# Activation quantisation's clip and rescale steps moved onto VectorE in PSUM, with a re-spaced ScalarE, GpSimd and TensorE schedule around it

A Trainium2 kernel in raw Bass, reviewed for correctness before it was run.

## The reference

~~~python
import numpy as np
import jax
import jax.numpy as jnp
def _softmax(x, axis=-1):
    return jax.nn.softmax(x, axis=axis)
def _gelu(x):
    return jax.nn.gelu(x, approximate=True)
def _silu(x):
    return jax.nn.silu(x)
def _sigmoid(x):
    return jax.nn.sigmoid(x)
def _layernorm(x, axis=-1, eps=1e-05):
    m = jnp.mean(x, axis=axis, keepdims=True)
    v = jnp.var(x, axis=axis, keepdims=True)
    return (x - m) / jnp.sqrt(v + eps)
def _scatter_add(tgt, idx, src, axis=0):
    return tgt.at[idx].add(src)
def _segment_sum(src, seg, n):
    return jax.ops.segment_sum(src, seg, n)
kernel_name = 'mk_prb_d1_jaxref_r8_250adb'
def setup_inputs(seed: int=0):
    np.random.seed(seed)
    _w = jnp.asarray
    def _L0_attn_setup():
        import jax, jax.numpy as jnp
        import numpy as np
        D_MODEL = 128
        D_STATE = 16
        D_CONV = 4
        EXPAND = 2
        D_INNER = EXPAND * D_MODEL
        DT_RANK = (D_MODEL + 15) // 16
        BATCH = 2
        SEQLEN = 128
        def _causal_conv_silu(x, w, b):
            k = w.shape[-1]
            y = jax.lax.conv_general_dilated(x, w, window_strides=(1,), padding=[(k - 1, 0)], dimension_numbers=('NCH', 'OIH', 'NCH'), feature_group_count=x.shape[1])
            return jax.nn.silu(y + b[None, :, None])
        def _ssm_scan(dA, dBx):
            def op(e1, e2):
                a1, b1 = e1
                a2, b2 = e2
                return (a1 * a2, a2 * b1 + b2)
            return jax.lax.associative_scan(op, (dA, dBx), axis=2)[1]
        def _mamba_dir(xz, conv_w, conv_b, xproj_w, dtproj_w, dt_bias, A_log, Dp):
            d_inner = xz.shape[1] // 2
            x, z = (xz[:, :d_inner], xz[:, d_inner:])
            u = _causal_conv_silu(x, conv_w, conv_b)
            x_dbl = jnp.einsum('bdl,kd->bkl', u, xproj_w)
            n = A_log.shape[1]
            r = dtproj_w.shape[1]
            delta = jnp.einsum('dr,brl->bdl', dtproj_w, x_dbl[:, :r])
            Bm = x_dbl[:, r:r + n]
            Cm = x_dbl[:, r + n:]
            delta = jax.nn.softplus(delta + dt_bias[None, :, None])
            A = -jnp.exp(A_log)
            dA = jnp.exp(jnp.einsum('bdl,dn->bdln', delta, A))
            dBx = jnp.einsum('bdl,bnl,bdl->bdln', delta, Bm, u)
            h = _ssm_scan(dA, dBx)
            y = jnp.einsum('bdln,bnl->bdl', h, Cm)
            y = y + Dp[None, :, None] * u
            return y * jax.nn.silu(z)
        key = jax.random.key(seed)
        ks = jax.random.split(key, 16)
        s_in = 1.0 / np.sqrt(D_MODEL)
        s_x = 1.0 / np.sqrt(D_INNER)
        dt_std = DT_RANK ** (-0.5)
        def dt_bias_init(k):
            dt = jnp.exp(jax.random.uniform(k, (D_INNER,)) * (np.log(0.1) - np.log(0.001)) + np.log(0.001))
            dt = jnp.clip(dt, 0.0001, None)
            return dt + jnp.log(-jnp.expm1(-dt))
        A_log = jnp.log(jnp.tile(jnp.arange(1, D_STATE + 1, dtype=jnp.float32)[None, :], (D_INNER, 1)))
        inp = {'hidden_states': jax.random.normal(ks[0], (BATCH, SEQLEN, D_MODEL), jnp.float32), 'in_proj_w': jax.random.normal(ks[1], (2 * D_INNER, D_MODEL), jnp.float32) * s_in, 'conv_w': jax.random.normal(ks[2], (D_INNER, 1, D_CONV), jnp.float32) * 0.3, 'conv_bias': jnp.zeros((D_INNER,), jnp.float32), 'x_proj_w': jax.random.normal(ks[3], (DT_RANK + 2 * D_STATE, D_INNER), jnp.float32) * s_x, 'dt_proj_w': jax.random.uniform(ks[4], (D_INNER, DT_RANK), jnp.float32, -dt_std, dt_std), 'dt_proj_bias': dt_bias_init(ks[5]), 'A_log': A_log, 'D_skip': jnp.ones((D_INNER,), jnp.float32), 'convb_w': jax.random.normal(ks[6], (D_INNER, 1, D_CONV), jnp.float32) * 0.3, 'convb_bias': jnp.zeros((D_INNER,), jnp.float32), 'x_proj_b_w': jax.random.normal(ks[7], (DT_RANK + 2 * D_STATE, D_INNER), jnp.float32) * s_x, 'dt_proj_b_w': jax.random.uniform(ks[8], (D_INNER, DT_RANK), jnp.float32, -dt_std, dt_std), 'dt_proj_b_bias': dt_bias_init(ks[9]), 'A_b_log': A_log, 'D_b_skip': jnp.ones((D_INNER,), jnp.float32), 'out_proj_w': jax.random.normal(ks[10], (D_MODEL, D_INNER), jnp.float32) * s_x}
        return inp
    _L0_attn_in = _L0_attn_setup()
    def _L0_ffn_setup():
        import jax, jax.numpy as jnp
        import numpy as np
        IN_FEATURES = 128
        ACT_BITS = 4
        def _hadamard(size: int) -> np.ndarray:
            h = np.array([[1.0]], dtype=np.float64)
            while h.shape[0] < size:
                h = np.block([[h, h], [h, -h]])
            return (h / np.sqrt(size)).astype(np.float32)
        def _quantize_activations(x, bits=ACT_BITS):
            pos = 2 ** (bits - 1) - 1
            neg = 2 ** (bits - 1)
            scale = jnp.clip(jnp.max(jnp.abs(jax.lax.stop_gradient(x)), axis=-1, keepdims=True), 1e-05) / pos
            q = jnp.clip(jnp.round(x / scale), -neg, pos) * scale
            return x + jax.lax.stop_gradient(q - x)
        def _ternary_quantize_ste(w):
            scale = jnp.clip(jnp.mean(jnp.abs(jax.lax.stop_gradient(w)), axis=1, keepdims=True), 1e-05)
            n = w / scale
            tern = jnp.where(n > 0.5, 1.0, jnp.where(n < -0.5, -1.0, 0.0))
            q = tern * scale
            return w + jax.lax.stop_gradient(q - w)
        key = jax.random.key(seed)
        k1, k2 = jax.random.split(key)
        x = jax.random.normal(k1, (8, 1024, IN_FEATURES), dtype=jnp.float32)
        bound = 1.0 / np.sqrt(IN_FEATURES)
        weight = jax.random.uniform(k2, (128, IN_FEATURES), dtype=jnp.float32, minval=-bound, maxval=bound)
        return {'x': x, 'weight': weight}
    _L0_ffn_in = _L0_ffn_setup()
    _d = {'L0_attn_hidden_states': _L0_attn_in['hidden_states'], 'L0_attn_in_proj_w': _L0_attn_in['in_proj_w'], 'L0_attn_conv_w': _L0_attn_in['conv_w'], 'L0_attn_conv_bias': _L0_attn_in['conv_bias'], 'L0_attn_x_proj_w': _L0_attn_in['x_proj_w'], 'L0_attn_dt_proj_w': _L0_attn_in['dt_proj_w'], 'L0_attn_dt_proj_bias': _L0_attn_in['dt_proj_bias'], 'L0_attn_A_log': _L0_attn_in['A_log'], 'L0_attn_D_skip': _L0_attn_in['D_skip'], 'L0_attn_convb_w': _L0_attn_in['convb_w'], 'L0_attn_convb_bias': _L0_attn_in['convb_bias'], 'L0_attn_x_proj_b_w': _L0_attn_in['x_proj_b_w'], 'L0_attn_dt_proj_b_w': _L0_attn_in['dt_proj_b_w'], 'L0_attn_dt_proj_b_bias': _L0_attn_in['dt_proj_b_bias'], 'L0_attn_A_b_log': _L0_attn_in['A_b_log'], 'L0_attn_D_b_skip': _L0_attn_in['D_b_skip'], 'L0_attn_out_proj_w': _L0_attn_in['out_proj_w'], 'L0_ffn_weight': _L0_ffn_in['weight']}
    _x0 = _d['L0_attn_hidden_states']
    _d['L0_attn_hidden_states'] = jax.random.normal(jax.random.fold_in(jax.random.key(seed), 1), (8, 512, 128), dtype=_x0.dtype)
    del _x0
    return _d
def reference(L0_attn_hidden_states, L0_attn_in_proj_w, L0_attn_conv_w, L0_attn_conv_bias, L0_attn_x_proj_w, L0_attn_dt_proj_w, L0_attn_dt_proj_bias, L0_attn_A_log, L0_attn_D_skip, L0_attn_convb_w, L0_attn_convb_bias, L0_attn_x_proj_b_w, L0_attn_dt_proj_b_w, L0_attn_dt_proj_b_bias, L0_attn_A_b_log, L0_attn_D_b_skip, L0_attn_out_proj_w, L0_ffn_weight):
    def _L0_attn_ref(hidden_states, in_proj_w, conv_w, conv_bias, x_proj_w, dt_proj_w, dt_proj_bias, A_log, D_skip, convb_w, convb_bias, x_proj_b_w, dt_proj_b_w, dt_proj_b_bias, A_b_log, D_b_skip, out_proj_w):
        import jax, jax.numpy as jnp
        import numpy as np
        D_MODEL = 128
        D_STATE = 16
        D_CONV = 4
        EXPAND = 2
        D_INNER = EXPAND * D_MODEL
        DT_RANK = (D_MODEL + 15) // 16
        BATCH = 2
        SEQLEN = 128
        def _causal_conv_silu(x, w, b):
            k = w.shape[-1]
            y = jax.lax.conv_general_dilated(x, w, window_strides=(1,), padding=[(k - 1, 0)], dimension_numbers=('NCH', 'OIH', 'NCH'), feature_group_count=x.shape[1])
            return jax.nn.silu(y + b[None, :, None])
        def _ssm_scan(dA, dBx):
            def op(e1, e2):
                a1, b1 = e1
                a2, b2 = e2
                return (a1 * a2, a2 * b1 + b2)
            return jax.lax.associative_scan(op, (dA, dBx), axis=2)[1]
        def _mamba_dir(xz, conv_w, conv_b, xproj_w, dtproj_w, dt_bias, A_log, Dp):
            d_inner = xz.shape[1] // 2
            x, z = (xz[:, :d_inner], xz[:, d_inner:])
            u = _causal_conv_silu(x, conv_w, conv_b)
            x_dbl = jnp.einsum('bdl,kd->bkl', u, xproj_w)
            n = A_log.shape[1]
            r = dtproj_w.shape[1]
            delta = jnp.einsum('dr,brl->bdl', dtproj_w, x_dbl[:, :r])
            Bm = x_dbl[:, r:r + n]
            Cm = x_dbl[:, r + n:]
            delta = jax.nn.softplus(delta + dt_bias[None, :, None])
            A = -jnp.exp(A_log)
            dA = jnp.exp(jnp.einsum('bdl,dn->bdln', delta, A))
            dBx = jnp.einsum('bdl,bnl,bdl->bdln', delta, Bm, u)
            h = _ssm_scan(dA, dBx)
            y = jnp.einsum('bdln,bnl->bdl', h, Cm)
            y = y + Dp[None, :, None] * u
            return y * jax.nn.silu(z)
        xz = jnp.einsum('ed,bld->bel', in_proj_w, hidden_states)
        out_f = _mamba_dir(xz, conv_w, conv_bias, x_proj_w, dt_proj_w, dt_proj_bias, A_log, D_skip)
        out_b = _mamba_dir(xz[:, :, ::-1], convb_w, convb_bias, x_proj_b_w, dt_proj_b_w, dt_proj_b_bias, A_b_log, D_b_skip)[:, :, ::-1]
        return jnp.einsum('bdl,od->blo', out_f + out_b, out_proj_w)
    def _L0_ffn_ref(x, weight):
        import jax, jax.numpy as jnp
        import numpy as np
        IN_FEATURES = 128
        ACT_BITS = 4
        def _hadamard(size: int) -> np.ndarray:
            h = np.array([[1.0]], dtype=np.float64)
            while h.shape[0] < size:
                h = np.block([[h, h], [h, -h]])
            return (h / np.sqrt(size)).astype(np.float32)
        def _quantize_activations(x, bits=ACT_BITS):
            pos = 2 ** (bits - 1) - 1
            neg = 2 ** (bits - 1)
            scale = jnp.clip(jnp.max(jnp.abs(jax.lax.stop_gradient(x)), axis=-1, keepdims=True), 1e-05) / pos
            q = jnp.clip(jnp.round(x / scale), -neg, pos) * scale
            return x + jax.lax.stop_gradient(q - x)
        def _ternary_quantize_ste(w):
            scale = jnp.clip(jnp.mean(jnp.abs(jax.lax.stop_gradient(w)), axis=1, keepdims=True), 1e-05)
            n = w / scale
            tern = jnp.where(n > 0.5, 1.0, jnp.where(n < -0.5, -1.0, 0.0))
            q = tern * scale
            return w + jax.lax.stop_gradient(q - w)
        H = jnp.asarray(_hadamard(IN_FEATURES))
        xh = x @ H
        xq = _quantize_activations(xh)
        wq = _ternary_quantize_ste(weight)
        return jnp.einsum('bsi,oi->bso', xq, wq)
    x = L0_attn_hidden_states
    xn = _layernorm(x, axis=-1)
    x = x + _L0_attn_ref(xn, L0_attn_in_proj_w, L0_attn_conv_w, L0_attn_conv_bias, L0_attn_x_proj_w, L0_attn_dt_proj_w, L0_attn_dt_proj_bias, L0_attn_A_log, L0_attn_D_skip, L0_attn_convb_w, L0_attn_convb_bias, L0_attn_x_proj_b_w, L0_attn_dt_proj_b_w, L0_attn_dt_proj_b_bias, L0_attn_A_b_log, L0_attn_D_b_skip, L0_attn_out_proj_w) + _L0_ffn_ref(xn, L0_ffn_weight)
    return x
_drawn_inputs = setup_inputs
def setup_inputs(seed=0):
    import zlib
    import numpy as np
    out = dict(_drawn_inputs(seed))
    spreads = {'L0_attn_conv_bias': (0.0, 0.1),
     'L0_attn_D_skip': (1.0, 0.6),
     'L0_attn_convb_bias': (0.0, 0.1),
     'L0_attn_D_b_skip': (1.0, 0.6)}
    factors = {'L0_attn_x_proj_w': 7.299,
     'L0_attn_dt_proj_w': 8.0,
     'L0_attn_dt_proj_bias': 8.0,
     'L0_attn_A_log': 8.0,
     'L0_attn_x_proj_b_w': 7.792,
     'L0_attn_dt_proj_b_w': 8.0,
     'L0_attn_dt_proj_b_bias': 8.0,
     'L0_attn_A_b_log': 8.0,
     'L0_ffn_weight': 4.382}
    for name, (base, spread) in spreads.items():
        noise = np.random.default_rng([zlib.crc32(name.encode()), seed]).standard_normal(out[name].shape)
        drawn = base * np.exp(spread * noise) if base else spread * noise
        out[name] = jnp.asarray(drawn.astype(out[name].dtype))
    for name, factor in factors.items():
        out[name] = (out[name] * factor).astype(out[name].dtype)
    return out
~~~

## The kernel before

This version passed the check below.

Parts that the change does not touch are left out, as marked.

~~~python
from contextlib import ExitStack
import numpy as np
import concourse.bass as bass
from concourse import mybir
F32 = mybir.dt.float32
ALU = mybir.AluOpType
ACT = mybir.ActivationFunctionType
AX = mybir.AxisListType
P = 128
NB, L, DM = 8, 512, 128
DI, NS, DR, TAPS = 256, 16, 8, 4
NH = DI // P
CB = 32
NJ = P // CB
NR = P // CB
NQ = NS // NR
SLOTS = NH * NQ
PER_B = 2 * SLOTS
NC = L // P
PAD = TAPS - 1
LN_EPS, Q_FLOOR, Q_POS, Q_NEG = 1e-5, 1e-5, 7.0, 8.0
ROUND = 12582912.0
DMA = 16
XC = 64
RING = 4
ACT_R = (0, 1, 2)
POOL_R = 3
NX = NQ - 1
def build(nc, x, win_t, wz_t, conv_w, cols, xproj_t, dt_t, a_log, wout_t, ffn_w, had, ident_d, sum_sel_d, spread_d, out):
    ctx = ExitStack()
    with ctx:
        def sb(name, shape):
            return ctx.enter_context(nc.sbuf_tensor(name, shape, F32))
        def ps(name, shape):
            return ctx.enter_context(nc.psum_tensor(name, shape, F32))
        def sem(name):
            return ctx.enter_context(nc.semaphore(name))
# ... lines 38 to 88 left out
        d_scr = [nc.dram_tensor(f"d_scr{d}", [NH, P, L], F32, kind="Internal").ap() for d in range(2)]
        bc_scr = [nc.dram_tensor(f"bc_scr{d}", [2 * NS, L], F32, kind="Internal").ap() for d in range(2)]
# ... lines 91 to 98 left out
        fwt_read = sem("fwt_read")
        weights_ready = sem("weights_ready")
        x_loaded = sem("x_loaded")
        xres_loaded = sem("xres_loaded")
        stats_ready = sem("stats_ready")
        ln_step = sem("ln_step")
        rstd_guess = sem("rstd_guess")
        xn_ready = sem("xn_ready")
        xnt_filled = sem("xnt_filled")
        xnt_ready = sem("xnt_ready")
        kept_ready = sem("kept_ready")
        had_filled = sem("had_filled")
        amax_ready = sem("amax_ready")
        q_step = sem("q_step")
        qinv_ready = sem("qinv_ready")
        had_read = sem("had_read")
        xq_ready = sem("xq_ready")
        xqt_filled = sem("xqt_filled")
        xqt_ready = sem("xqt_ready")
        z_filled = sem("z_filled")
        z_tanh = sem("z_tanh")
        gate_ready = sem("gate_ready")
        conv_filled = sem("conv_filled")
        u_step = sem("u_step")
        u_sig = sem("u_sig")
        u_ready = sem("u_ready")
        xdbl_filled = sem("xdbl_filled")
        xdbl_ready = sem("xdbl_ready")
        bt_filled = sem("bt_filled")
        bt_ready = sem("bt_ready")
        dt_filled = sem("dt_filled")
# ... lines 130 to 135 left out
        dut_filled = sem("dut_filled")
        dut_ready = sem("dut_ready")
        bc_stored = sem("bc_stored")
        b_loaded = [sem(f"b_loaded{d}") for d in range(2)]
# ... lines 140 to 157 left out
        def batches(eng, body):
# ... lines 159 to 161 left out
            body(NB - 1)
        def first(b):
            return isinstance(b, int) and b == 0
        def last(b):
            return isinstance(b, int) and b == NB - 1
        @block.sync
        def _(sp):
# ... lines 169 to 201 left out
            for d in range(2):
                sp.dma_start(conv_wt[d][:, :, :], conv_w[d:d + 1].broadcast_to([P, TAPS, DI])).then_inc(conv_loaded, DMA)
            sp.dma_start(wz[:, :], wz_t).then_inc(w_loaded, DMA)
            sp.dma_start(col[:, :, :, :], cols).then_inc(w_loaded, DMA)
# ... lines 206 to 215 left out
            def body(b):
                if not last(b):
                    load_x(b + 1)
                spread(1, 2 * b + 1)
                if not last(b):
                    spread(0, 2 * b + 2)
                if not first(b):
                    store_out(b - 1)
                load_res(b)
            batches(sp, body)
            store_out(NB - 1)
            sp.wait_ge(out_stored, DMA * NB)
        W_LOADS = 7 + 4
        WIN = hst[0][:, 0, 0:DI]
        fw = t_log[:, 0, 0:DM]
        ft = t_log[:, 0, DM:2 * DM]
        @block.scalar
        def _(act):
            act.dma_start(WIN, win_t).then_inc(conv_loaded, DMA)
            act.dma_start(fw, ffn_w).then_inc(conv_loaded, DMA)
            act.dma_start(ident[:, :], ident_d).then_inc(conv_loaded, DMA)
            def log_var(b):
                act.wait_ge(ln_step, 14 * b + 8)
                nc.scalar.activation(rstd[:, :], var[:, :], ACT.Ln).then_inc(rstd_guess, 1)
            def guess_rstd(b):
                act.wait_ge(rstd_guess, 2 * b + 1)
                nc.scalar.activation(rstd[:, :], rstd[:, :], ACT.Exp, scale=-0.5).then_inc(rstd_guess, 1)
            def normalize(b):
                act.wait_ge(ln_step, 14 * b + 14)
                wait(act, xqt_filled, b - 1)
                for c in range(NC):
                    ins = nc.scalar.activation(xn[:, c, :], x_ln[:, c, :], ACT.Identity, bias=shift[:, c:c + 1], scale=rstd[:, c:c + 1])
                ins.then_inc(xn_ready, 1)
            def keep_xnt(b):
                act.wait_ge(xnt_filled, b + 1)
                wait(act, conv_filled, 4 * b)
                wait(act, z_filled, 2 * b)
                nc.scalar.activation(xnt[:, PAD:PAD + L], pb[:, 0, :], ACT.Copy).then_inc(xnt_ready, 1)
            def keep_longer(b):
                act.wait_ge(xnt_ready, b + 1)
                wait(act, had_filled, b)
                nc.scalar.activation(xnt_kept[:, :], xnt[:, PAD:PAD + L], ACT.Copy).then_inc(kept_ready, 1)
            def keep_xqt(b):
                act.wait_ge(xqt_filled, b + 1)
                nc.scalar.activation(xqt[:, :], pb[:, 0, :], ACT.Copy).then_inc(xqt_ready, 1)
            def u_sigmoid(d, V, h):
                act.wait_ge(conv_filled, 2 * V + h + 1)
                wait(act, delta_ready, V)
                nc.scalar.activation(t_exp[:, h, :], pb[:, 1 - h, :], ACT.Tanh, bias=half_bias[:, d, h:h + 1], scale=0.5).then_inc(u_step, 1)
                act.wait_ge(u_step, 2 * V + h + 1)
                nc.scalar.activation(t_exp[:, h, :], t_exp[:, h, :], ACT.Copy, bias=0.5, scale=0.5).then_inc(u_sig, 1)
            def keep_xdbl(d, V):
                act.wait_ge(xdbl_filled, V + 1)
                wait(act, dt_filled, 2 * V - 2)
                wait(act, bc_stored, DMA * V - DMA)
                nc.scalar.activation(xdbl[d][0:XC, :], pb[0:XC, 1, :], ACT.Copy).then_inc(xdbl_ready, 1)
            def keep_bt(d, V):
                act.wait_ge(bt_filled, V + 1)
                wait(act, bm_pool, NX * (V - 1))
                nc.scalar.activation(b_t[d][:, :, :], pb[:, 0, 0:NC * NS].rearrange("p (c n) -> p c n", c=NC), ACT.Copy).then_inc(bt_ready, 1)
            def softplus_in(d, V):
                wait(act, u_ready, 2 * V + 2)
                wait(act, delta_stored, DMA * V)
# ... lines 279 to 283 left out
            def softplus_log(V):
# ... lines 285 to 291 left out
                nc.scalar.activation(t_log[:, :, :], pb[:, :, :], ACT.Ln).then_inc(log_ready, 1)
            def keep_dut(d, V, n):
                act.wait_ge(dut_filled, 2 * V + n + 1)
                wait(act, bm_pool, NX * (V - 1))
                nc.scalar.activation(du_t[d][:, 2 * n:2 * n + 2, :, :],
                                     pb[:, 1 - n, :].rearrange("p (c j e) -> p c j e", c=2, j=NH * NJ), ACT.Copy).then_inc(dut_ready, 1)
            def z_sigmoid(b):
                wait(act, y_read, 2 * b)
                for h in range(NH):
                    act.wait_ge(z_filled, 2 * b + h + 1)
                    nc.scalar.activation(gate[:, h, :], pb[:, h, :], ACT.Tanh, scale=0.5).then_inc(z_tanh, 1)
            def inputs_t(d, U, q, c):
                if c % 2 == 0:
                    act.wait_ge(dut_ready, 2 * U + c // 2 + 1)
                if c == 0:
                    act.wait_ge(bt_ready, U + 1)
                    wait(act, t_filled, 2 * (SLOTS * U + (4 if q == 3 else -2 if q == 1 else 0)))
                for r in ACT_R:
                    n = NR * q + r
# ... lines 311 to 313 left out
            def decays(b, d, s, p):
                S = PER_B * b + SLOTS * d + s
# ... lines 316 to 323 left out
            nc.scalar.activation(neg_a[:, :, :, :, :], neg_a[:, :, :, :, :], ACT.Exp).then_inc(a_exp, 1)
            log_var(0)
            guess_rstd(0)
            normalize(0)
            keep_xnt(0)
            act.wait_ge(weights_ready, 3)
            u_sigmoid(0, 0, 0)
            u_sigmoid(0, 0, 1)
            keep_xdbl(0, 0)
            keep_bt(0, 0)
            softplus_in(0, 0)
            softplus_log(0)
            keep_dut(0, 0, 0)
            keep_dut(0, 0, 1)
            inputs_t(0, 0, 1, 0)
            inputs_t(0, 0, 1, 1)
            def unit(b, d):
                U = 2 * b + d
                V, e = U + 1, 1 - d
                nxt = d == 0 or not last(b)
                def next_inputs(s, half):
                    if s == 7 and nxt:
                        inputs_t(e, V, 1, half)
                    if s == 0:
                        inputs_t(d, U, 1, 2 + half)
                    if s in (1, 2):
                        inputs_t(d, U, 2, 2 * (s - 1) + half)
                    if (s, half) in ((3, 1), (4, 0), (4, 1), (5, 0)):
                        inputs_t(d, U, 3, 2 * s + half - 7)
                for s in range(SLOTS):
                    decays(b, d, s, 0)
                    if s == 7 and d == 1 and nxt:
                        keep_dut(e, V, 1)
                    next_inputs(s, 0)
                    if s == 0 and nxt:
                        u_sigmoid(e, V, 0)
                    if s == 2 and nxt:
                        keep_bt(e, V)
                    if s == 3 and nxt:
                        softplus_log(V)
                        if d == 0 and not last(b):
                            log_var(b + 1)
                            guess_rstd(b + 1)
                    if s == 5 and d == 0:
                        z_sigmoid(b)
                    if s == 6 and d == 0:
                        if not last(b):
                            keep_xnt(b + 1)
                        keep_dut(e, V, 0)
                    decays(b, d, s, 1)
                    next_inputs(s, 1)
                    if s == 0 and nxt:
                        u_sigmoid(e, V, 1)
                    if s == 1:
                        if nxt:
                            keep_xdbl(e, V)
                        if d == 0 and not first(b):
                            keep_xqt(b - 1)
                    if s == 2 and nxt:
                        softplus_in(e, V)
                    if s == 4 and d == 0:
                        keep_longer(b)
                        if not last(b):
                            normalize(b + 1)
                    if s == 6 and nxt:
                        keep_dut(e, V, 1 - d)
            def body(b):
                unit(b, 0)
                unit(b, 1)
            batches(act, body)
            keep_xqt(NB - 1)
        @block.vector
        def _(dve):
            def statistics(b):
                dve.wait_ge(x_loaded, DMA * (b + 1))
                wait(dve, xn_ready, b)
                for c in range(NC):
                    ins = nc.vector.bn_stats(stats[:, c, :], x_ln[:, c, :])
                ins.then_inc(stats_ready, 1)
            def token_max(b):
                dve.wait_ge(had_filled, b + 1)
                wait(dve, xq_ready, b)
                xh = pb[:, 0, :].rearrange("p (c i) -> p c i", c=NC)
                nc.vector.tensor_reduce(amax[:, :], xh, AX.X, ALU.max, apply_absolute_value=True).then_inc(amax_ready, 1)
            def quantize(b):
                dve.wait_ge(q_step, 2 * b + 1)
                nc.vector.reciprocal(qinv[:, :], qscale[:, :]).then_inc(qinv_ready, 1)
                dve.wait_ge(qinv_ready, b + 1)
                wait(dve, xqt_filled, b)
                for c in range(NC):
                    ins = nc.vector.tensor_scalar(xq[:, c, :], pb[:, 0, P * c:P * (c + 1)], qinv[:, c:c + 1], ROUND, ALU.mult, ALU.add)
                ins.then_inc(had_read, 1)
            def gates(b, h):
                dve.wait_ge(z_tanh, 2 * b + h + 1)
                nc.vector.scalar_tensor_tensor(gate[:, h, :], gate[:, h, :], 1.0, pb[:, h, :], ALU.add, ALU.mult).then_inc(gate_ready, 1)
            def make_u(d, V, h):
                dve.wait_ge(u_sig, 2 * V + h + 1)
                wait(dve, sum_done, SLOTS * (V - 2) + NH)
                nc.vector.scalar_tensor_tensor(u[d][:, h, :], pb[:, 1 - h, :], col[:, d, 0, h:h + 1], t_exp[:, h, :], ALU.add, ALU.mult).then_inc(u_ready, 1)
            def log1p(V):
                dve.wait_ge(log_ready, V + 1)
                nc.vector.scalar_tensor_tensor(pb[:, :, :], pb[:, :, :], 1.0, t_log[:, :, :], ALU.subtract, ALU.subtract).then_inc(cor_step, 1)
                dve.wait_ge(cor_step, 2 * V + 1)
                nc.vector.scalar_tensor_tensor(pb[:, :, :], pb[:, :, :], 0.0, t_exp[:, :, :], ALU.max, ALU.subtract).then_inc(cor_step, 1)
            def delta(V):
                dve.wait_ge(cor_step, 2 * V + 2)
                nc.vector.tensor_tensor(t_pos[:, :, :], t_pos[:, :, :], pb[:, :, :], ALU.subtract).then_inc(delta_ready, 1)
            def times_b(b, d, s, p):
                S = PER_B * b + SLOTS * d + s
                two = slice(2 * p, 2 * p + 2)
                if s == 0 and p == 0:
                    dve.wait_ge(b_loaded[d], DMA * NR * (b + 1))
                dve.wait_ge(t_filled, 2 * S + p + 1)
                nc.vector.tensor_tensor(b_ps[:, two, :], b_ps[:, two, :], b_rep[d][:, :].unsqueeze(1).broadcast_to([P, 2, L]), ALU.mult).then_inc(b_scaled, 1)
            def scan(b, d, s, p):
                S = PER_B * b + SLOTS * d + s
                two = slice(2 * p, 2 * p + 2)
                if s < NH:
                    times_b(b, d, s, p)
                    dve.wait_ge(b_scaled, 2 * NH * (2 * b + d) + 2 * s + p + 1)
                else:
                    dve.wait_ge(t_filled, 2 * S + p + 1)
                dve.wait_ge(decay_done, 2 * S + p + 1)
                if p == 0:
                    wait(dve, sum_done, S - RING + 1)
                nc.vector.tensor_tensor_scan(hst[s % RING][:, two, :].rearrange("p j l -> p (j l)"),
                                             da[s % 2][:, two, :].rearrange("p j l -> p (j l)"),
                                             b_ps[:, two, :].rearrange("p j l -> p (j l)"),
                                             0.0, ALU.mult, ALU.add).then_inc(scan_done, 1)
            def gate_y(b, h):
                dve.wait_ge(sum_done, PER_B * (b + 1) - NH + h + 1)
                dve.wait_ge(gate_ready, 2 * b + 2)
                nc.vector.tensor_tensor(y_gated[:, h, :], y[:, h, :], gate[:, h, :], ALU.mult).then_inc(y_read, 1)
            def add_residual(b, at):
                dve.wait_ge(out_filled, b + 1)
                dve.wait_ge(xres_loaded, DMA * (b + 1))
                nc.vector.tensor_tensor(x_res[:, :, :], at.rearrange("p (c o) -> p c o", c=NC), x_res[:, :, :], ALU.add).then_inc(out_ready, 1)
            statistics(0)
            for n in range(2):
                nc.vector.memset(da[n][:, :, 0:1], 0.0).then_inc(zeroed, 1)
            dve.wait_ge(conv_loaded, DMA * 5)
            for d in range(2):
                nc.vector.tensor_tensor(conv_wt[d][:, :, :], conv_wt[d][:, :, :], hst[0][:, 0:1, 0:DI].broadcast_to([P, TAPS, DI]), ALU.mult).then_inc(weights_ready, 1)
            dve.wait_ge(w_loaded, DMA * W_LOADS)
            nc.vector.tensor_scalar(half_bias[:, :, :], col[:, :, 0, :], 0.5, None, ALU.mult).then_inc(weights_ready, 1)
            for d in range(2):
                for h in range(NH):
                    nc.vector.tensor_scalar(skip[:, d, h, :], ident[:, :], col[:, d, 2, h:h + 1], None, ALU.mult).then_inc(set_step, 1)
            nc.vector.tensor_scalar(wout[:, :, :], wout[:, :, :], 0.5, None, ALU.mult).then_inc(weights_ready, 1)
            dve.wait_ge(a_exp, 1)
            nc.vector.tensor_scalar(neg_a[:, :, :, :, :], neg_a[:, :, :, :, :], -1.0, None, ALU.mult).then_inc(weights_ready, 1)
            nc.vector.tensor_reduce(fcol[:, 0:1], fw, AX.X, ALU.add, apply_absolute_value=True).then_inc(set_step, 1)
            dve.wait_ge(set_step, 5)
            nc.vector.tensor_scalar(fcol[:, 1:2], fcol[:, 0:1], 1.0 / DM, Q_FLOOR, ALU.mult, ALU.max).then_inc(set_step, 1)
            dve.wait_ge(set_step, 6)
            nc.vector.tensor_scalar(fcol[:, 2:3], fcol[:, 1:2], 0.5, None, ALU.mult).then_inc(set_step, 1)
            nc.vector.tensor_scalar(fcol[:, 3:4], fcol[:, 1:2], -0.5, None, ALU.mult).then_inc(set_step, 1)
            dve.wait_ge(set_step, 8)
            nc.vector.tensor_scalar(ft, fw, fcol[:, 3:4], None, ALU.is_lt).then_inc(set_step, 1)
            dve.wait_ge(set_step, 9)
            nc.vector.scalar_tensor_tensor(ft, fw, fcol[:, 2:3], ft, ALU.is_gt, ALU.subtract).then_inc(set_step, 1)
            dve.wait_ge(set_step, 10)
            nc.vector.tensor_scalar(ft, ft, fcol[:, 1:2], None, ALU.mult).then_inc(fw_ready, 1)
            dve.wait_ge(fwt_filled, 1)
            nc.vector.tensor_copy(wq_t[:, :], pb[:, 1, 0:DM]).then_inc(fwt_read, 1)
            make_u(0, 0, 0)
            make_u(0, 0, 1)
            log1p(0)
            delta(0)
            def unit(b, d):
                U = 2 * b + d
# ... lines 495 to 532 left out
        def _(pool):
            def states_times_c(b, d, s, p):
                S = PER_B * b + SLOTS * d + s
                q, h = divmod(s, NH)
                pool.wait_ge(scan_done, 2 * S + p + 1)
                if s == 0 and p == 0:
                    pool.wait_ge(c_loaded[d], DMA * NR * (b + 1))
                two = slice(2 * p, 2 * p + 2)
                nc.gpsimd.tensor_tensor(hst[s % RING][:, two, :], hst[s % RING][:, two, :], c_rep[d][:, q:q + 1, :].broadcast_to([P, 2, L]), ALU.mult).then_inc(prod_done, 1)
            def inputs_free(U, q):
                pool.wait_ge(dut_ready, 2 * U + 2)
                pool.wait_ge(bt_ready, U + 1)
                wait(pool, t_filled, 2 * (SLOTS * U + (4 if q == 3 else -2 if q == 1 else 0)))
            def inputs_t(d, q):
                n = NR * q + POOL_R
                by_c = b_t[d][:, :, n:n + 1].unsqueeze(3).broadcast_to([P, NC, NH * NJ, CB])
                nc.gpsimd.tensor_tensor(dbx_t[(NX * d + q - 1) % 2][:, :, :, POOL_R, :], du_t[d][:, :, :, :], by_c, ALU.mult).then_inc(bm_pool, 1)
            def make_du(d, V):
                pool.wait_ge(delta_ready, V + 1)
                pool.wait_ge(u_ready, 2 * V + 2)
                wait(pool, dut_filled, 2 * V)
                nc.gpsimd.tensor_tensor(du[:, :, :], t_pos[:, :, :], u[d][:, :, :], ALU.mult).then_inc(du_ready, 1)
            def moments(b):
                pool.wait_ge(stats_ready, b + 1)
                nc.gpsimd.tensor_tensor(msum[:, :], stats[:, :, 1], stats[:, :, 4], ALU.add).then_inc(ln_step, 1)
                nc.gpsimd.tensor_tensor(mdiff[:, :], stats[:, :, 1], stats[:, :, 4], ALU.subtract).then_inc(ln_step, 1)
                nc.gpsimd.tensor_tensor(var[:, :], stats[:, :, 2], stats[:, :, 5], ALU.add).then_inc(ln_step, 1)
                pool.wait_ge(ln_step, 14 * b + 3)
                nc.gpsimd.tensor_tensor(mdiff[:, :], mdiff[:, :], mdiff[:, :], ALU.mult).then_inc(ln_step, 1)
                nc.gpsimd.tensor_scalar(var[:, :], var[:, :], 1.0 / DM, LN_EPS, ALU.mult, ALU.add).then_inc(ln_step, 1)
                nc.gpsimd.tensor_scalar(msum[:, :], msum[:, :], -0.5, None, ALU.mult).then_inc(ln_step, 1)
                pool.wait_ge(ln_step, 14 * b + 4)
                nc.gpsimd.tensor_tensor(mdiff[:, :], mdiff[:, :], const[:, 0, :], ALU.mult).then_inc(ln_step, 1)
                pool.wait_ge(ln_step, 14 * b + 7)
                nc.gpsimd.tensor_tensor(var[:, :], var[:, :], mdiff[:, :], ALU.add).then_inc(ln_step, 1)
            def refine(b):
                pool.wait_ge(rstd_guess, 2 * b + 2)
                nc.gpsimd.tensor_tensor(shift[:, :], rstd[:, :], rstd[:, :], ALU.mult).then_inc(ln_step, 1)
                nc.gpsimd.tensor_tensor(var[:, :], var[:, :], const[:, 2, :], ALU.mult).then_inc(ln_step, 1)
                pool.wait_ge(ln_step, 14 * b + 10)
                nc.gpsimd.tensor_tensor(shift[:, :], shift[:, :], var[:, :], ALU.mult).then_inc(ln_step, 1)
                pool.wait_ge(ln_step, 14 * b + 11)
                nc.gpsimd.tensor_tensor(shift[:, :], const[:, 1, :], shift[:, :], ALU.subtract).then_inc(ln_step, 1)
                pool.wait_ge(ln_step, 14 * b + 12)
                nc.gpsimd.tensor_tensor(rstd[:, :], rstd[:, :], shift[:, :], ALU.mult).then_inc(ln_step, 1)
                pool.wait_ge(ln_step, 14 * b + 13)
                nc.gpsimd.tensor_tensor(shift[:, :], msum[:, :], rstd[:, :], ALU.mult).then_inc(ln_step, 1)
            def max_known(b):
                pool.wait_ge(amax_ready, b + 1)
            def scales(b):
                nc.gpsimd.tensor_scalar(qscale[:, :], amax[:, :], Q_FLOOR, 1.0 / Q_POS, ALU.max, ALU.mult).then_inc(q_step, 1)
            def had_free(b):
                pool.wait_ge(had_read, b + 1)
            def clip(b):
                nc.gpsimd.tensor_scalar(xq[:, :, :], xq[:, :, :], ROUND, Q_POS, ALU.subtract, ALU.min).then_inc(q_step, 1)
            def clipped(b):
                pool.wait_ge(q_step, 2 * b + 2)
            def rescale(b):
                for c in range(NC):
                    ins = nc.gpsimd.tensor_scalar(xq[:, c, :], xq[:, c, :], -Q_NEG, qscale[:, c:c + 1], ALU.max, ALU.mult)
                ins.then_inc(xq_ready, 1)
            for n, value in enumerate((0.25, 1.5, 0.5)):
                nc.gpsimd.memset(const[:, n, :], value).then_inc(const_ready, 1)
            pool.wait_ge(const_ready, 3)
            for d in range(2):
                nc.gpsimd.memset(xproj[d][:, :, :], 0.0).then_inc(zeroed, 1)
                nc.gpsimd.memset(dtw[d][:, :], 0.0).then_inc(zeroed, 1)
            for d in range(2):
                nc.gpsimd.memset(xnt[:, d * (PAD + L):d * (PAD + L) + PAD], 0.0).then_inc(zeroed, 1)
            moments(0)
            refine(0)
            make_du(0, 0)
            inputs_free(0, 1)
            inputs_t(0, 1)
            def unit(b, d):
                U = 2 * b + d
                V, e = U + 1, 1 - d
                nxt = d == 0 or not last(b)
                for s in range(SLOTS):
                    if s == 7 and d == 1:
                        had_free(b)
                    states_times_c(b, d, s, 0)
                    if s == 1:
                        inputs_free(U, 2)
                        inputs_t(d, 2)
                    if s == 3:
                        inputs_free(U, 3)
                        inputs_t(d, 3)
                    if s == 4 and nxt:
                        make_du(e, V)
                    if s == 7 and nxt:
                        inputs_free(V, 1)
                        inputs_t(e, 1)
                    if s == 7 and d == 1:
                        clip(b)
                        clipped(b)
                    if s == 5 and d == 1:
                        max_known(b)
                    states_times_c(b, d, s, 1)
                    if s == 5 and d == 1:
                        scales(b)
                    if s == 7 and d == 1:
                        rescale(b)
                    if d == 0 and not last(b):
                        if s == 1:
                            moments(b + 1)
                        if s == 3:
                            refine(b + 1)
            def body(b):
                unit(b, 0)
                unit(b, 1)
            batches(pool, body)
        @block.tensor
        def _(pe):
            mm = nc.tensor.matmul
            tr = nc.tensor.transpose
            def conv(d, V, h, taps, free, count):
                wait(pe, free, count)
                for k in taps:
                    end = 2 * PAD + L - k
                    window = xnt[:, end - 1:end - 1 - L:-1] if d else xnt[:, k:k + L]
                    ins = mm(pb[:, 1 - h, :], conv_wt[d][:, k, P * h:P * (h + 1)], window, start=k == 0, stop=k == TAPS - 1)
                if TAPS - 1 in taps:
                    ins.then_inc(conv_filled, 1)
            def x_proj(d, V):
# ... lines 658 to 667 left out
            def steps(d, h, free, count):
                pe.wait_ge(free, count)
                mm(pb[:, h, :], dtw[d][0:XC, P * h:P * (h + 1)], xdbl[d][0:XC, :], start=True, stop=True).then_inc(dt_filled, 1)
            def du_transposed(V, n, free, count):
                pe.wait_ge(du_ready, V + 1)
                wait(pe, free, count)
                for c in (2 * n, 2 * n + 1):
                    for h in range(NH):
                        at = DI * (c - 2 * n) + P * h
                        ins = tr(pb[:, 1 - n, at:at + P], du[:, h, P * c:P * (c + 1)], ident[:, :])
                ins.then_inc(dut_filled, 1)
            def transpose_xn(b, free, count):
# ... lines 680 to 690 left out
            def transpose_xq(b, free, count):
                pe.wait_ge(xq_ready, b + 1)
                pe.wait_ge(free, count)
                for c in range(NC):
                    ins = tr(pb[:, 0, P * c:P * (c + 1)], xq[:, c, :], ident[:, :])
                ins.then_inc(xqt_filled, 1)
            def z_proj(b, h, free, count):
                pe.wait_ge(xnt_ready, b + 1)
                pe.wait_ge(free, count)
                mm(pb[:, h, :], wz[:, P * h:P * (h + 1)], xnt[:, PAD:PAD + L], start=True, stop=True).then_inc(z_filled, 1)
# ... lines 701 to 711 left out
            def inputs(b, d, s, p):
                S = PER_B * b + SLOTS * d + s
# ... lines 714 to 728 left out
            def sum_states(b, d, s):
                S = PER_B * b + SLOTS * d + s
# ... lines 731 to 748 left out
            pe.wait_ge(weights_ready, 5)
            pe.wait_ge(xnt_ready, 1)
            conv(0, 0, 0, range(TAPS), fwt_read, 1)
            conv(0, 0, 1, range(TAPS), xnt_ready, 1)
# ... lines 753 to 762 left out
            def unit(b, d):
                U = 2 * b + d
                V, e = U + 1, 1 - d
                nxt = d == 0 or not last(b)
                def next_inputs(s, p):
                    if s < SLOTS - 1:
                        inputs(b, d, s + 1, p)
                    elif nxt:
                        inputs(b + d, e, 0, p)
                for s in range(SLOTS):
                    next_inputs(s, 0)
                    if s == 1 and nxt:
                        if d == 0 and not first(b):
                            b_transposed(e, V, xqt_ready, b)
                        else:
                            b_transposed(e, V, u_ready, 2 * V + 2)
                        steps(e, 1, xdbl_ready, V + 1)
                    if s == 4:
                        if d == 0:
                            z_proj(b, 0, delta_ready, V + 1)
                            z_proj(b, 1, delta_ready, V + 1)
                        elif nxt:
                            hadamard(b, delta_ready, V + 1)
                        else:
                            hadamard(b, dut_ready, 2 * U + 2)
                    if s == 5 and d == 1 and not first(b):
                        project(b - 1, (2, 3), xqt_ready, b)
                    if s == 6:
                        if d == 0 and last(b):
                            du_transposed(V, 1, gate_ready, 2 * b + 1)
                        elif d == 0:
                            du_transposed(V, 1, xnt_ready, b + 2)
                        elif nxt:
                            du_transposed(V, 0, out_ready, b)
                    if s == 7 and not last(b):
                        if d == 0:
                            conv(d, U + 2, 1, range(TAPS), dut_ready, 2 * V + 2)
                        else:
                            conv(d, U + 2, 0, range(TAPS), dut_ready, 2 * V + 1)
                    next_inputs(s, 1)
                    if s == 0:
                        if nxt:
                            x_proj(e, V)
                        if d == 0 and not first(b):
                            transpose_xq(b - 1, u_ready, 2 * V + 2)
                    if s == 1 and nxt:
                        steps(e, 0, bt_ready, V + 1)
                    if s == 4 and d == 1 and not first(b):
                        if nxt:
                            project(b - 1, (0, 1), delta_ready, V + 1)
                        else:
                            project(b - 1, (0, 1), dut_ready, 2 * U + 1)
                    if s == 5 and d == 0:
                        if not last(b):
                            transpose_xn(b + 1, gate_ready, 2 * b + 1)
                        du_transposed(V, 0, gate_ready, 2 * b + 2)
                    if s == 6 and nxt:
                        if d == 1:
                            du_transposed(V, 1, had_read, b + 1)
                        elif not last(b):
                            pe.wait_ge(xnt_ready, b + 2)
                            conv(d, U + 2, 0, range(TAPS), dut_ready, 2 * V + 1)
                    if s == 7 and d == 1 and not last(b):
                        conv(d, U + 2, 1, range(TAPS), dut_ready, 2 * V + 2)
                    if s > 0:
                        sum_states(b, d, s - 1)
                    elif d == 1:
                        sum_states(b, 0, SLOTS - 1)
                    elif not first(b):
                        sum_states(b - 1, 1, SLOTS - 1)
            def body(b):
                unit(b, 0)
                unit(b, 1)
            batches(pe, body)
            transpose_xq(NB - 1, had_read, NB)
            sum_states(NB - 1, 1, SLOTS - 1)
            project(NB - 1, range(NC), out_ready, NB - 1)
def constants():
    had = np.array([[1.0]])
    while had.shape[0] < DM:
        had = np.block([[had, had], [had, -had]])
    had = (had / np.sqrt(DM)).astype(np.float32)
    ident = np.eye(P, dtype=np.float32)
    sum_sel = np.tile(np.eye(CB, dtype=np.float32), (NR, 1))
    return had, ident, sum_sel, np.ascontiguousarray(np.tile(sum_sel.T, (NJ, 1)))
def kernel(**inputs):
    import concourse.bacc as bacc
    from concourse.bass_utils import run_bass_kernel_spmd
    v = {k.replace("L0_attn_", ""): np.asarray(a) for k, a in inputs.items()}
    sides = [("conv_w", "conv_bias", "x_proj_w", "dt_proj_w", "dt_proj_bias", "A_log", "D_skip"),
# ... lines 853 to 871 left out
    args = [nc.dram_tensor(k, a.shape, F32, kind="ExternalInput").ap() for k, a in arrays.items()]
    out = nc.dram_tensor("out", [NB, L, DM], F32, kind="ExternalOutput").ap()
# ... lines 874 to 877 left out
~~~

## The change

The clip and rescale steps of the 4-bit activation quantiser leave GpSimd. VectorE now runs all three steps, in place in PSUM bank 0 until the last one writes `xq`, so one semaphore `xq_ready` both publishes `xq` and frees the bank. ScalarE's evacuations and `inputs_t` chunks are spread so that each half slot carries about the same extra work. The convolutions, `refine` and `normalize` move to match, and a wait in `normalize` that program order already covers is dropped.

~~~diff
--- before.py
+++ after.py
@@ -110,9 +110,9 @@
         had_filled = sem("had_filled")
         amax_ready = sem("amax_ready")
         q_step = sem("q_step")
         qinv_ready = sem("qinv_ready")
-        had_read = sem("had_read")
+        xq_step = sem("xq_step")
         xq_ready = sem("xq_ready")
         xqt_filled = sem("xqt_filled")
         xqt_ready = sem("xqt_ready")
         z_filled = sem("z_filled")
@@ -241,9 +241,8 @@
                 act.wait_ge(rstd_guess, 2 * b + 1)
                 nc.scalar.activation(rstd[:, :], rstd[:, :], ACT.Exp, scale=-0.5).then_inc(rstd_guess, 1)
             def normalize(b):
                 act.wait_ge(ln_step, 14 * b + 14)
-                wait(act, xqt_filled, b - 1)
                 for c in range(NC):
                     ins = nc.scalar.activation(xn[:, c, :], x_ln[:, c, :], ACT.Identity, bias=shift[:, c:c + 1], scale=rstd[:, c:c + 1])
                 ins.then_inc(xn_ready, 1)
             def keep_xnt(b):
@@ -335,59 +334,63 @@
             softplus_log(0)
             keep_dut(0, 0, 0)
             keep_dut(0, 0, 1)
             inputs_t(0, 0, 1, 0)
-            inputs_t(0, 0, 1, 1)
             def unit(b, d):
                 U = 2 * b + d
                 V, e = U + 1, 1 - d
                 nxt = d == 0 or not last(b)
-                def next_inputs(s, half):
-                    if s == 7 and nxt:
-                        inputs_t(e, V, 1, half)
-                    if s == 0:
-                        inputs_t(d, U, 1, 2 + half)
-                    if s in (1, 2):
-                        inputs_t(d, U, 2, 2 * (s - 1) + half)
-                    if (s, half) in ((3, 1), (4, 0), (4, 1), (5, 0)):
-                        inputs_t(d, U, 3, 2 * s + half - 7)
                 for s in range(SLOTS):
                     decays(b, d, s, 0)
-                    if s == 7 and d == 1 and nxt:
-                        keep_dut(e, V, 1)
-                    next_inputs(s, 0)
-                    if s == 0 and nxt:
-                        u_sigmoid(e, V, 0)
-                    if s == 2 and nxt:
-                        keep_bt(e, V)
+                    if s == 0:
+                        if d == 0 and not first(b):
+                            keep_dut(d, U, 1)
+                        inputs_t(d, U, 1, 1)
+                    if s == 1:
+                        inputs_t(d, U, 1, 3)
+                        if nxt:
+                            u_sigmoid(e, V, 1)
+                    if s == 2:
+                        if nxt:
+                            keep_xdbl(e, V)
+                        if d == 0 and not first(b):
+                            keep_xqt(b - 1)
+                        inputs_t(d, U, 2, 2)
                     if s == 3 and nxt:
                         softplus_log(V)
-                        if d == 0 and not last(b):
-                            log_var(b + 1)
-                            guess_rstd(b + 1)
-                    if s == 5 and d == 0:
-                        z_sigmoid(b)
-                    if s == 6 and d == 0:
+                    if s in (4, 5):
+                        inputs_t(d, U, 3, 2 * (s - 4))
+                    if s == 6 and d == 0 and not last(b):
+                        normalize(b + 1)
+                    if s == 7 and d == 0:
                         if not last(b):
                             keep_xnt(b + 1)
                         keep_dut(e, V, 0)
                     decays(b, d, s, 1)
-                    next_inputs(s, 1)
-                    if s == 0 and nxt:
-                        u_sigmoid(e, V, 1)
+                    if s == 0:
+                        inputs_t(d, U, 1, 2)
+                        if nxt:
+                            u_sigmoid(e, V, 0)
                     if s == 1:
+                        inputs_t(d, U, 2, 0)
+                        inputs_t(d, U, 2, 1)
+                    if s == 2:
+                        inputs_t(d, U, 2, 3)
                         if nxt:
-                            keep_xdbl(e, V)
-                        if d == 0 and not first(b):
-                            keep_xqt(b - 1)
-                    if s == 2 and nxt:
-                        softplus_in(e, V)
-                    if s == 4 and d == 0:
+                            keep_bt(e, V)
+                            softplus_in(e, V)
+                    if s == 3 and d == 0 and not last(b):
+                        log_var(b + 1)
+                        guess_rstd(b + 1)
+                    if s in (4, 5):
+                        inputs_t(d, U, 3, 2 * (s - 4) + 1)
+                    if s == 5 and d == 0:
+                        z_sigmoid(b)
+                    if s == 6 and d == 0:
                         keep_longer(b)
-                        if not last(b):
-                            normalize(b + 1)
-                    if s == 6 and nxt:
+                    if s == 7 and nxt:
                         keep_dut(e, V, 1 - d)
+                        inputs_t(e, V, 1, 0)
             def body(b):
                 unit(b, 0)
                 unit(b, 1)
             batches(act, body)
@@ -405,15 +408,22 @@
                 wait(dve, xq_ready, b)
                 xh = pb[:, 0, :].rearrange("p (c i) -> p c i", c=NC)
                 nc.vector.tensor_reduce(amax[:, :], xh, AX.X, ALU.max, apply_absolute_value=True).then_inc(amax_ready, 1)
             def quantize(b):
-                dve.wait_ge(q_step, 2 * b + 1)
+                dve.wait_ge(q_step, b + 1)
                 nc.vector.reciprocal(qinv[:, :], qscale[:, :]).then_inc(qinv_ready, 1)
                 dve.wait_ge(qinv_ready, b + 1)
                 wait(dve, xqt_filled, b)
                 for c in range(NC):
-                    ins = nc.vector.tensor_scalar(xq[:, c, :], pb[:, 0, P * c:P * (c + 1)], qinv[:, c:c + 1], ROUND, ALU.mult, ALU.add)
-                ins.then_inc(had_read, 1)
+                    at = slice(P * c, P * (c + 1))
+                    ins = nc.vector.tensor_scalar(pb[:, 0, at], pb[:, 0, at], qinv[:, c:c + 1], ROUND, ALU.mult, ALU.add)
+                ins.then_inc(xq_step, 1)
+                dve.wait_ge(xq_step, 2 * b + 1)
+                nc.vector.tensor_scalar(pb[:, 0, :], pb[:, 0, :], ROUND, Q_POS, ALU.subtract, ALU.min).then_inc(xq_step, 1)
+                dve.wait_ge(xq_step, 2 * b + 2)
+                for c in range(NC):
+                    ins = nc.vector.tensor_scalar(xq[:, c, :], pb[:, 0, P * c:P * (c + 1)], -Q_NEG, qscale[:, c:c + 1], ALU.max, ALU.mult)
+                ins.then_inc(xq_ready, 1)
             def gates(b, h):
                 dve.wait_ge(z_tanh, 2 * b + h + 1)
                 nc.vector.scalar_tensor_tensor(gate[:, h, :], gate[:, h, :], 1.0, pb[:, h, :], ALU.add, ALU.mult).then_inc(gate_ready, 1)
             def make_u(d, V, h):
@@ -580,18 +590,8 @@
             def max_known(b):
                 pool.wait_ge(amax_ready, b + 1)
             def scales(b):
                 nc.gpsimd.tensor_scalar(qscale[:, :], amax[:, :], Q_FLOOR, 1.0 / Q_POS, ALU.max, ALU.mult).then_inc(q_step, 1)
-            def had_free(b):
-                pool.wait_ge(had_read, b + 1)
-            def clip(b):
-                nc.gpsimd.tensor_scalar(xq[:, :, :], xq[:, :, :], ROUND, Q_POS, ALU.subtract, ALU.min).then_inc(q_step, 1)
-            def clipped(b):
-                pool.wait_ge(q_step, 2 * b + 2)
-            def rescale(b):
-                for c in range(NC):
-                    ins = nc.gpsimd.tensor_scalar(xq[:, c, :], xq[:, c, :], -Q_NEG, qscale[:, c:c + 1], ALU.max, ALU.mult)
-                ins.then_inc(xq_ready, 1)
             for n, value in enumerate((0.25, 1.5, 0.5)):
                 nc.gpsimd.memset(const[:, n, :], value).then_inc(const_ready, 1)
             pool.wait_ge(const_ready, 3)
             for d in range(2):
@@ -608,10 +608,8 @@
                 U = 2 * b + d
                 V, e = U + 1, 1 - d
                 nxt = d == 0 or not last(b)
                 for s in range(SLOTS):
-                    if s == 7 and d == 1:
-                        had_free(b)
                     states_times_c(b, d, s, 0)
                     if s == 1:
                         inputs_free(U, 2)
                         inputs_t(d, 2)
@@ -622,22 +620,17 @@
                         make_du(e, V)
                     if s == 7 and nxt:
                         inputs_free(V, 1)
                         inputs_t(e, 1)
-                    if s == 7 and d == 1:
-                        clip(b)
-                        clipped(b)
                     if s == 5 and d == 1:
                         max_known(b)
                     states_times_c(b, d, s, 1)
                     if s == 5 and d == 1:
                         scales(b)
-                    if s == 7 and d == 1:
-                        rescale(b)
                     if d == 0 and not last(b):
                         if s == 1:
                             moments(b + 1)
-                        if s == 3:
+                        if s == 4:
                             refine(b + 1)
             def body(b):
                 unit(b, 0)
                 unit(b, 1)
@@ -795,11 +788,10 @@
                         elif nxt:
                             du_transposed(V, 0, out_ready, b)
                     if s == 7 and not last(b):
                         if d == 0:
-                            conv(d, U + 2, 1, range(TAPS), dut_ready, 2 * V + 2)
-                        else:
-                            conv(d, U + 2, 0, range(TAPS), dut_ready, 2 * V + 1)
+                            pe.wait_ge(xnt_ready, b + 2)
+                        conv(d, U + 2, 0, range(TAPS), dut_ready, 2 * V + 1)
                     next_inputs(s, 1)
                     if s == 0:
                         if nxt:
                             x_proj(e, V)
@@ -817,13 +809,10 @@
                             transpose_xn(b + 1, gate_ready, 2 * b + 1)
                         du_transposed(V, 0, gate_ready, 2 * b + 2)
                     if s == 6 and nxt:
                         if d == 1:
-                            du_transposed(V, 1, had_read, b + 1)
-                        elif not last(b):
-                            pe.wait_ge(xnt_ready, b + 2)
-                            conv(d, U + 2, 0, range(TAPS), dut_ready, 2 * V + 1)
-                    if s == 7 and d == 1 and not last(b):
+                            du_transposed(V, 1, xq_ready, b + 1)
+                    if s == 7 and not last(b):
                         conv(d, U + 2, 1, range(TAPS), dut_ready, 2 * V + 2)
                     if s > 0:
                         sum_states(b, d, s - 1)
                     elif d == 1:
@@ -833,9 +822,9 @@
             def body(b):
                 unit(b, 0)
                 unit(b, 1)
             batches(pe, body)
-            transpose_xq(NB - 1, had_read, NB)
+            transpose_xq(NB - 1, xq_ready, NB)
             sum_states(NB - 1, 1, SLOTS - 1)
             project(NB - 1, range(NC), out_ready, NB - 1)
 def constants():
     had = np.array([[1.0]])
~~~

## The check

The check is the build for the chip, then a run in the instruction-level simulator with its race detector on. The run must end, and the outputs must be finite and agree with the reference within bounds. The ways it can end:

A. it passes
B. a data race: two accesses to the same memory (SBUF, PSUM or DRAM) that nothing orders, a PSUM bank conflict among them
C. a semaphore race: a wait that different increments can meet, or an increment or clear that is not ordered with a wait and can change what the wait sees
D. deadlock or hang: instructions wait on each other for ever, whether the build finds the cycle, the simulator stops, or the run times out
E. NaN or inf turns up in an output or on the way
F. wrong values: finite, but they differ from the reference by more than the check allows
G. a read of memory that was never written or still holds another tile's data, or an access out of bounds
H. the build refuses the kernel: no space, an operand or instruction that the hardware rules do not allow, or a check of the builder such as low-precision accumulation
I. the chip stops the program with an error

## The review, before the run

The DVE slot order and the bodies of `decays`, `inputs`, `x_proj` and `hadamard` are not shown. They are unchanged, so their old constraints are taken as met. The shape of `da[s % 2]` implies that decays of slot S wait for scan S-2. The single `b_ps` implies that inputs of slot S wait for scan S-1.

**Quantiser semaphores.** `q_step` now rises once per batch (`scales`), and the wait is `b + 1`. `xq_step` rises twice per batch, with waits at `2 * b + 1` and `2 * b + 2`. `xq_ready` rises once, now from DVE. Each has a single incrementing engine.

**`qscale` and `amax` reuse.** Pool no longer waits for DVE to finish with `qscale` through `had_free`. The order survives: `token_max(b+1)` waits for `xq_ready` at `b+1`, after the last `qscale` read of `quantize(b)`. Its `amax_ready` then gates `scales(b+1)`. `amax` is safe because `quantize(b)` waited for `scales(b)`.

**Bank 0 after the Hadamard product.** DVE holds it through step 3. The next writer is `du_transposed(V, 1, xq_ready, b + 1)`, or `transpose_xq(NB - 1, xq_ready, NB)` at the end. Both wait for the last read.

**Dropped wait in `normalize`.** The wait suggests that `xn` and `xq` share storage. `normalize(b+1)` at slot 6 of unit (b,0) needs `xqt_filled >= b`. `keep_xqt(b-1)` at slot 2 of that unit already waits for exactly b on ScalarE. For b=0 nothing is needed. In the other direction, `quantize(b)` follows `had_filled`, which follows `transpose_xn(b+1)` on PE.

**`keep_dut` across the unit boundary (least trusted).** For d=1, `keep_dut(0, V, 0)` runs at (7,1). `keep_dut(0, V, 1)` runs in the next unit as `keep_dut(d, U, 1)` after `decays(0,0)`.
- Counts: at b=1, U=2 it waits for `dut_filled` 6, which is 2 per unit over units 0 to 2. The prologue covers b=0, and unit (7,1) emits none.
- PE at slot 7 holds `conv(...,1)` for `dut_ready` 2V+2, and Pool holds `inputs_free(V, 1)` for the same value before its (7,1) product.
- ScalarE gets there needing only scan (b,1,6,0), the delta spread and PE's slot-6 transpose. None needs PE's slot-7 convolution or Pool's second half, so no cycle forms.
- Bank 0 is overwritten by that convolution only after 2V+2, bank 1 only after 2V+1.

**Later `normalize` and `keep_xnt`.** PE slot 5 (`transpose_xn`) now waits for ScalarE (6,0). That needs scan (4,0) and Pool's `refine` after product (4,1), whose inputs PE issued at slot 3. `rstd_guess` comes from ScalarE (3,1). PE slot 6 waits for `xnt_ready` before `inputs(7,1)`. ScalarE (7,0) needs only scan 5 and the slot-5 transpose. `keep_longer(b)` at (6,1) still precedes `keep_xnt(b+1)`.

**`inputs_t` order.** Chunks still come as q=1 c0–3, q=2 c0–3, q=3 c0–3. The last are at (1,0), (2,1) and (5,1), and PE needs them at slots 1, 3 and 5. ScalarE reaches those halves on scans of slot -1, 0 and 3. The `dbx_t` reuse waits at c=0 are unchanged. Chunk c=2 at (0,1) follows the second `keep_dut`.

**Other moves.**
- `u_sigmoid` keeps h=0 before h=1, so the `u_step` counts hold.
- PE slot 1 waits for `keep_xdbl`/`keep_xqt` at (2,0), where `decays` waits only for scan (0,0). `keep_bt` at (2,1) needs scan (0,1).
- `z_sigmoid` at (5,1) follows `z_proj` at PE slot 4 and needs only scan 3.
- PE still waits for `xnt_ready` `b + 2` before the first convolution that uses the new `xnt`.

**Operand rules and numerics.** Each new DVE instruction has one PSUM tensor input, fp32 PSUM or SBUF output, and any pointer scalar in SBUF. That is within the Trainium skill's "PSUM — Partial Sum Buffer" limit of one PSUM tensor input. The arithmetic and its order are the same as before.

**Residual risk.** A hidden wait could have relied on the old ScalarE order, or a leftover `had_read` could sit in an omitted line.

Chances: A 85%, B 4%, C 1%, D 6%, E 0.5%, F 1%, G 0.5%, H 1.5%, I 0.5%.

Forecast: A

## The result

The version failed with a data race.

~~~text
RaceCondition: Single-core race (core 0)
WRITE(xnt) without proper synchronization with prior op READ(xnt) which is Activation instruction #112, but this WRITE is only synchronized with Activation instructions through #109.
Prior Instruction I-429 : ACT Activation wait:S[xnt_ready]>=1 out=[dt.float32@xnt_kept_set:[[512, 128], [1, 512]]] in=[dt.float32@xnt_set+3:[[518, 128], [1, 512]], 0, 1, 0] func=ActivationFunctionType.Copy  update:S[kept_ready]++1
Current Instruction I-436 : ACT Activation wait:S[z_filled]>=2 out=[dt.float32@xnt_set+3:[[518, 128], [1, 512]]] in=[dt.float32@pb_set:[[1024, 128], [1, 512]], 0, 1, 0] func=ActivationFunctionType.Copy  update:S[xnt_ready]++1
~~~

## The repair

A later version passed the same check. Against the failing version:

~~~diff
--- before.py
+++ after.py
@@ -243,18 +243,19 @@
             def normalize(b):
                 act.wait_ge(ln_step, 14 * b + 14)
                 for c in range(NC):
                     ins = nc.scalar.activation(xn[:, c, :], x_ln[:, c, :], ACT.Identity, bias=shift[:, c:c + 1], scale=rstd[:, c:c + 1])
                 ins.then_inc(xn_ready, 1)
             def keep_xnt(b):
                 act.wait_ge(xnt_filled, b + 1)
                 wait(act, conv_filled, 4 * b)
                 wait(act, z_filled, 2 * b)
+                wait(act, kept_ready, b)
                 nc.scalar.activation(xnt[:, PAD:PAD + L], pb[:, 0, :], ACT.Copy).then_inc(xnt_ready, 1)
             def keep_longer(b):
                 act.wait_ge(xnt_ready, b + 1)
                 wait(act, had_filled, b)
                 nc.scalar.activation(xnt_kept[:, :], xnt[:, PAD:PAD + L], ACT.Copy).then_inc(kept_ready, 1)
             def keep_xqt(b):
                 act.wait_ge(xqt_filled, b + 1)
                 nc.scalar.activation(xqt[:, :], pb[:, 0, :], ACT.Copy).then_inc(xqt_ready, 1)
             def u_sigmoid(d, V, h):
~~~

## Why

The two instructions in the message can be named from their waits. The prior one waits for `S[xnt_ready]>=1` and copies `xnt_set` to `xnt_kept_set`. That is `keep_longer(b)` with `b + 1` = 1, so b = 0. The current one waits for `S[z_filled]>=2` and copies `pb_set` to `xnt_set`. That is `keep_xnt(b)` with `2 * b` = 2, so b = 1. `keep_longer(0)` saves `xnt` into `xnt_kept`, and `keep_xnt(1)` overwrites `xnt`. Both run on ScalarE, and the detector wants a semaphore path between them, not just issue order.

`keep_xnt(b)` waits for three things: `xnt_filled`, `conv_filled` and `z_filled`. All three count TensorE matmuls or transposes. None names `kept_ready`, the semaphore that `keep_longer` raises. In this kernel the write could therefore be ordered after the read only through chains that start on ScalarE at `keep_longer` or behind it.

In the passing version the order at the second half of slot 4 was `keep_longer(b)` and then `normalize(b + 1)`. The increment of `xn_ready` sits on the last activation of `normalize`, after `keep_longer` in ScalarE's order. TensorE transposes that `xn` and raises `xnt_filled`, and `keep_xnt(b + 1)` waits for `b + 2` of it. Knowing that `normalize(b + 1)` was done meant knowing that `keep_longer(b)` was done.

The change reversed the pair:

- slot 6, first half: `normalize(b + 1)`
- slot 6, second half: `decays(b, d, 6, 1)`, then `keep_longer(b)`
- slot 7, first half: `decays(b, d, 7, 0)`, then `keep_xnt(b + 1)`

The chain through `xnt_filled` now ends at `normalize(b + 1)`, which comes before `keep_longer(b)`. The message says just this: the write is synchronized "through #109" and the read is #112. The gap of three fits if #109 is the last activation of `normalize` and `decays(0, 0, 6, 1)` issues two instructions. The body of `decays` is left out, so that is not counted out. The other two waits do not help. `z_filled` at 2 comes from TensorE's slot 4. `conv_filled` at 4 counts the convolutions of units 0 and 1. Neither consumes what `keep_longer(0)` produces.

The repair is one line in `keep_xnt`: `wait(act, kept_ready, b)`. `keep_longer` raises `kept_ready` once per batch, so `keep_xnt(b + 1)` waits for `b + 1`, which is the increment of `keep_longer(b)`. For b = 0 the wait asks for a count of 0. It is a wait on the reader's completion, so it cures the missing order and does not merely silence the check. It cannot block for ever, because `keep_longer(b)` stands before `keep_xnt(b + 1)` on the same queue. The repair changes no other line. The quantiser on VectorE, the moved `inputs_t` chunks, `keep_dut` and the convolutions stay as they were, and the repaired version passed with them.

Putting `keep_longer(b)` back ahead of `normalize(b + 1)` should also restore the old chain (not run).

The evidence leaves one link open. The body of `transpose_xn` is left out, so its wait on `xn_ready` and its increment of `xnt_filled` are inferred. Other chains may also have covered the pair before the change: `z_sigmoid(b)` and the last q=3 chunk of `inputs_t` both stood between `keep_longer(b)` and `keep_xnt(b + 1)`, and both now stand ahead of `keep_longer(b)`.

## On a chip

Harm on a chip looks unlikely but is not ruled out. The Trainium skill's "PSUM — Partial Sum Buffer" calls ScalarE's queue strict FIFO, and `decays(b, d, 7, 0)` stands between the read and the write; the same-engine staleness measured in "VectorE: DVE Perf Modes" is a read after a write, not a write after a read. No page or run shown tests a ScalarE write overtaking an earlier ScalarE read.

## The review in hindsight

The review reached the right pair and closed it with the wrong kind of argument: "`keep_longer(b)` at (6,1) still precedes `keep_xnt(b+1)`." That treats issue order on ScalarE as order between the read and the write of `xnt`. It did not ask which semaphore the write waits for that implies the read is finished.

The code does not rely on issue order where an engine reads back its own result. `guess_rstd` waits for `rstd_guess`, which `log_var` raised on the same engine. `u_sigmoid` waits for its own `u_step`, and VectorE waits for its own `xq_step`. Those are reads after writes; carried over to a write after a read, the pattern asks for a wait in `keep_xnt` that leads back to `keep_longer`, and its three waits all count TensorE work.

Following `xnt_filled` back gives `transpose_xn`, then `normalize`. The diff shows `normalize(b + 1)` moving from just after `keep_longer(b)` to half a slot before it. That reversal was visible in the printed hunks, and the review itself listed slot 6 for one and (6,1) for the other.

Its handling of the dropped `xqt_filled` wait was sound by contrast. There it pointed to an earlier wait on the same engine for the same count. The same test applied to `xnt` would have found nothing. Letter B was given 4%.

## What to carry to other kernels

When instructions on ScalarE, VectorE or GpSimd are reordered, list each pair on one engine that touches the same buffer with at least one write, and name the wait or explicit drain that proves the earlier one complete. The race detector did not accept queue order for this write after a read on one engine. A chain that leaves the engine and returns, and that starts from an increment on a compute instruction, covers only that instruction and the engine's compute instructions ahead of it, so swapping an instruction with that increment's carrier can remove the order without any wait being edited. A direct wait for the reader's own increment keeps the order in any schedule that leaves the reader ahead of the writer on the queue; with the reader moved behind the writer, that wait would never be met.
